# A change to a kernel

A Trainium2 kernel in raw Bass. Each change is traced through the code before it is run; then its result is given, and at the end why.

## The inputs

From the reference program:

~~~python
kernel_name = 'mk_dlrm_tower_d1_rec_r8_baf3f6'
~~~

The reference program's inputs, by name, type and shape:

~~~text
dense_ctx: float32 [512, 16]
ids: int32 [512, 39]
tbl_0: float32 [125000, 16]
tbl_1: float32 [1250, 16]
tbl_2: float32 [125000, 16]
tbl_3: float32 [125000, 16]
tbl_4: float32 [1000, 16]
tbl_5: float32 [1000, 16]
tbl_6: float32 [1000, 16]
tbl_7: float32 [12500, 16]
tbl_8: float32 [125000, 16]
tbl_9: float32 [125000, 16]
tbl_10: float32 [125000, 16]
tbl_11: float32 [1000, 16]
tbl_12: float32 [1250, 16]
tbl_13: float32 [12500, 16]
tbl_14: float32 [125000, 16]
tbl_15: float32 [125000, 16]
tbl_16: float32 [1000, 16]
tbl_17: float32 [1250, 16]
tbl_18: float32 [12500, 16]
tbl_19: float32 [1250, 16]
tbl_20: float32 [1250, 16]
tbl_21: float32 [1250, 16]
tbl_22: float32 [12500, 16]
tbl_23: float32 [125000, 16]
tbl_24: float32 [12500, 16]
tbl_25: float32 [12500, 16]
tbl_26: float32 [1000, 16]
tbl_27: float32 [1250, 16]
tbl_28: float32 [1000, 16]
tbl_29: float32 [12500, 16]
tbl_30: float32 [1000, 16]
tbl_31: float32 [1000, 16]
tbl_32: float32 [125000, 16]
tbl_33: float32 [125000, 16]
tbl_34: float32 [1000, 16]
tbl_35: float32 [1250, 16]
tbl_36: float32 [125000, 16]
tbl_37: float32 [12500, 16]
tbl_38: float32 [12500, 16]
W_top1: float32 [272, 512]
b_top1: float32 [512]
W_top2: float32 [512, 256]
b_top2: float32 [256]
W_top3: float32 [256, 1]
L0_rec_W0: float32 [128, 1521]
L0_rec_W1: float32 [128, 4992]
~~~

## The kernel

This version passes the check below. Parts that the changes do not touch are left out, as marked.

~~~python
from contextlib import ExitStack
import numpy as np
import concourse.bass as bass
from concourse import mybir
F32 = mybir.dt.float32
F32R = mybir.dt.float32r
I32 = mybir.dt.int32
ALU = mybir.AluOpType
ACT = mybir.ActivationFunctionType
P = 128
B, F, D, H = 512, 39, 16, 128
M1, M2, DENSE = 512, 256, 16
TILES = B // P
CB = 512 // D
COLS = P // CB
ALL = TILES * COLS
NG, GB = 4, 8
GF = F + 1
CHUNKS = 6
LEFT = F * (F + 1) // 2 - CHUNKS * P
STEPS = 4
SLOTS = COLS * STEPS
END = ALL * STEPS
SIZES = [125000, 1250, 125000, 125000, 1000, 1000, 1000, 12500, 125000, 125000, 125000, 1000, 1250, 12500,
         125000, 125000, 1000, 1250, 12500, 1250, 1250, 1250, 12500, 125000, 12500, 12500, 1000, 1250, 1000,
# ... lines 26 to 38 stand in the diff
LO = 64
ROWS = LO + F
# ... lines 41 to 53 stand in the diff
    return [p % 32 for p in range(96)] + [32 + (p % 7) for p in range(21)] + extra
def pair_tables():
    base = base_fields()
    want = [CHUNKS * base.count(v) + (v < LEFT) for v in range(F)]
    out = [{v} | {(v + s) % F for s in range(1, F // 2 + 1)} for v in range(F)]
    while True:
        over = [v for v in range(F) if len(out[v]) > want[v]]
# ... lines 61 to 83 left out
SPLIT_X_AT = {split_step(k): k for k in range(1, ALL)}
TURN_AT = {STEPS * (k + 1) + (1 if k + 2 <= LATE_COLS else 0): k for k in range(ALL)}
def t_uses():
    uses = [("base", 0)]
    for n in range(END + 1):
        if n in BASE_AT:
            uses.append(("base", BASE_AT[n]))
        if n in TURN_AT:
            uses.append(("xT", TURN_AT[n]))
    return uses
# ... lines 94 to 118 stand in the diff
        def sb(name, shape, dt=F32):
            return ctx.enter_context(nc.sbuf_tensor(name, shape, dt))
        def ps(name, shape):
# ... lines 122 to 139 stand in the diff
        ident_sb = sb("ident_sb", [P, P])
        base_sb = sb("base_sb", [P, 2, 512])
        prod = sb("prod", [P, STEPS, 2, 512])
        prod_hi = sb("prod_hi", [P, STEPS, 2, 512], F32R)
        prod_lo = sb("prod_lo", [P, LAST, 2, 512], F32R)
        w0_hi = sb("w0_hi", [P, CHUNKS + 1, H], F32R)
        w0_lo = sb("w0_lo", [P, CHUNKS, H], F32R)
        w1_sb = sb("w1_sb", [P, F, H])
        x1_sb = sb("x1_sb", [P, 2, 512])
        x1T_hi = sb("x1T_hi", [P, COLS, NG, H], F32R)
        x1T_lo = sb("x1T_lo", [P, COLS, NG, H], F32R)
        e_diag = [sb(f"e_diag{i}", [P, GB, NG, 2 * GF], F32R) for i in range(COLS)]
        gram_sb = sb("gram_sb", [P, GF, P])
        z1T = sb("z1T", [P, B])
        z2T = sb("z2T", [P, B])
        dense3_r = sb("dense3_r", [LROWS, B], F32R)
        wt1_sb = sb("wt1_sb", [P, 2, M1])
        wt1d3_r = sb("wt1d3_r", [LROWS, M1], F32R)
        wt2_sb = sb("wt2_sb", [P, M1 // P, M2])
# ... lines 159 to 179 stand in the diff
        dense3_sb, wt1d3_sb = z1T[0:LROWS, :], z2T[0:LROWS, :]
        wt1_hi, wt1_lo = prod_hi[:, 0, :, :], prod_lo[:, 0, :, :]
# ... lines 182 to 187 left out
        h1_lo = x1T_lo_flat[:, 0:4 * E].rearrange("p (k n) -> p k n", n=E)
# ... lines 189 to 194 left out
        sel_ps = [ps(f"sel_ps{i}", [P, 2, 512]) for i in range(2)]
        xt_pair = ps("xt_ps", [P, 2, 512])
        x1_ps, t_ps = xt_pair[:, 0, :], xt_pair[:, 1, :]
        gz_pair = ps("gz_ps", [P, 2, 512])
# ... lines 199 to 204 left out
        ids_in = sem("ids_in")
        index_ready = sem("index_ready")
        consts_in = sem("consts_in")
# ... lines 208 to 210 left out
        keys_in = sem("keys_in")
        small_a_in = sem("small_a_in")
        looked_up = [sem(f"looked_up{k}") for k in range(ALL)]
        small_stored = [sem(f"small_stored{t}") for t in range(TILES)]
        rows_stored = [sem(f"rows_stored{k}") for k in range(ALL)]
        x_in = [sem(f"x_in{i}") for i in range(BUFS)]
        x_small_in = [sem(f"x_small_in{i}") for i in range(BUFS)]
        rows_hi_done = sem("rows_hi_done")
        rows_lo_done = sem("rows_lo_done")
# ... lines 220 to 231 stand in the diff
        sel_ready = sem("sel_ready")
        w0_sum = sem("w0_sum")
# ... lines 234 to 236 left out
        emb_hi_done = sem("emb_hi_done")
        emb_lo_done = sem("emb_lo_done")
        emb_stored = sem("emb_stored")
# ... lines 240 to 248 left out
        diag_in = [sem(f"diag_in{i}") for i in range(COLS)]
# ... lines 250 to 270 left out
        y_out = sem("y_out")
        block = ctx.enter_context(nc.Block())
# ... lines 273 to 308 stand in the diff
                    sp.wait_ge(g_done, (t - 1) * SLOTS + NG * (c + 1))
                for k in range(GB):
# ... lines 311 to 383 stand in the diff
                return sel_r[0:ROWS, c * P:(c + 1) * P]
            def t_turn(use):
                if use != T_USES[0]:
                    pe.wait_ge(t_free, t_count(use) - 1)
            def base_rows(k):
# ... lines 389 to 392 left out
                nc.tensor.matmul(t_ps, selector(0), embT[:, k % 2, :], start=True, stop=True).then_inc(t_full, 1)
# ... lines 394 to 412 left out
            def main(n):
                k, s = divmod(n, STEPS)
                if n == 0:
                    pe.wait_ge(w0_ready, 1)
                if s == 0 and k > 0:
                    pe.wait_ge(x1_taken, k)
                pe.wait_ge(lo_done, n + 1)
                if s < LAST:
                    for a in range(2):
                        i = 2 * s + a
                        hi, lo = prod_hi[:, s, a, :], prod_lo[:, s, a, :]
                        nc.tensor.matmul(x1_ps, w0_hi[:, i, :], hi, start=(i == 0), stop=False)
                        nc.tensor.matmul(x1_ps, w0_hi[:, i, :], lo, start=False, stop=False)
                        mm = nc.tensor.matmul(x1_ps, w0_lo[:, i, :], hi, start=False, stop=False)
                else:
                    mm = nc.tensor.matmul(x1_ps, w0_hi[0:LROWS, CHUNKS, :], prod_hi[0:LROWS, s, 0, :],
                                          start=False, stop=True)
                mm.then_inc(main_done, 1)
            def gram(i):
                t, c, g = i // SLOTS, i // NG % COLS, i % NG
                if g == 0:
                    pe.wait_ge(t_free, t_count(("xT", i // NG)))
                    pe.wait_ge(diag_in[c], (t + 1) * 16 * GB)
                if i > 1:
                    pe.wait_ge(g_taken, i - 1)
                if t > 0 and (c, g) == (0, 1):
                    pe.wait_ge(z_taken, 2 * t)
                o = gz_ps[g % 2][:, 0:GB * GF].rearrange("p (b f) -> p b f", f=GF)
                e_hi, e_lo = e_diag[c][:, :, g, 0:GF], e_diag[c][:, :, g, GF:2 * GF]
                nc.tensor.matmul(o, x1T_hi[:, c, g, :], e_hi, start=True, stop=False)
                nc.tensor.matmul(o, x1T_hi[:, c, g, :], e_lo, start=False, stop=False)
                nc.tensor.matmul(o, x1T_lo[:, c, g, :], e_hi, start=False, stop=True).then_inc(g_done, 1)
            def layer2(t, j0, j1):
                if j0 == 0:
                    pe.wait_ge(g_taken, (t + 1) * SLOTS)
# ... lines 448 to 454 left out
            def tower1(m):
# ... lines 456 to 459 left out
                if m % 2 == 0:
                    pe.wait_ge(mult_done, END - 1 + m // 2)
                cols = slice(m * P, (m + 1) * P)
# ... lines 463 to 468 left out
            def tower2(m):
                if m == 0:
                    pe.wait_ge(wt_ready, 2)
                    pe.wait_ge(x1_taken, ALL)
                cols = slice(m * P, (m + 1) * P)
                for k in range(M1 // P):
                    pe.wait_ge(h1_lo_done, k + 1)
                    nc.tensor.matmul(h2_ps[m], wt2_hi[:, k, cols], h1_hi[:, k, :], start=(k == 0), stop=False)
                    nc.tensor.matmul(h2_ps[m], wt2_hi[:, k, cols], h1_lo[:, k, :], start=False, stop=False)
                    mm = nc.tensor.matmul(h2_ps[m], wt2_lo[:, k, cols], h1_hi[:, k, :], start=False,
                                          stop=(k == M1 // P - 1))
                mm.then_inc(h2_ps_done, 1)
            def eighth(pair, f):
# ... lines 482 to 506 stand in the diff
            def keep_busy(times, n):
                for _ in range(times):
                    nc.tensor.matmul(sel_ps[1][:, 0, 0:n], small_a[0:KEYS_A, 0:P], small_a[0:KEYS_A, 0:n],
# ... lines 510 to 523 stand in the diff
            for n in range(END):
                k, s = divmod(n, STEPS)
                if n in BASE_AT:
# ... lines 527 to 545 stand in the diff
                gram(i)
                if i % 2 == 1:
                    tower1(i // 2 - 28)
            layer2(TILES - 1, 0, F)
            pe.wait_ge(tower_in, 5 * 16)
            tower2(0)
            pe.wait_ge(z_taken, 2 * TILES)
            for m in range(M1 // P):
                o = h1_late_ps[:, m * P:(m + 1) * P]
                cols = slice(m * P, (m + 1) * P)
# ... lines 556 to 576 left out
        def _(act):
            def copy(o, i):
                return nc.scalar.activation(o, i, ACT.Copy)
            def split_x(k):
                if k >= 2:
                    act.wait_ge(sel_done, STEPS * (k - 1))
                if k < DIRECT:
                    act.wait_ge(looked_up[k], 16 * PER_COL)
                    if k > 0:
# ... lines 586 to 611 stand in the diff
                    act.wait_ge(mult_done, STEPS * (k - 1))
                copy(base_sb[:, k % 2, :], t_ps).then_inc(t_free, 1)
            def take_x1T(k):
                act.wait_ge(t_full, t_count(("xT", k)))
                copy(x1T_hi[:, k % COLS, :, :].rearrange("p n h -> p (n h)"), t_ps).then_inc(xT_hi_done, 1)
            def products_hi(n):
# ... lines 618 to 621 left out
                if s < LAST:
                    copy(prod_hi[:, s, :, :], prod[:, s, :, :]).then_inc(hi_done, 1)
                else:
                    copy(prod_hi[0:LROWS, s, 0, :], prod[0:LROWS, s, 0, :]).then_inc(hi_done, 1)
            def take_x1(k):
                act.wait_ge(main_done, STEPS * (k + 1))
                copy(x1_sb[:, k % 2, :], x1_ps).then_inc(x1_taken, 1)
            def take_gram(i):
                act.wait_ge(g_done, i + 1)
                if i % SLOTS == 0 and i > 0:
                    act.wait_ge(z_taken, 2 * (i // SLOTS))
                b0 = i % SLOTS * GB
                copy(gram_sb[:, :, b0:b0 + GB].rearrange("p j b -> p b j"),
                     gz_ps[i % 2][:, 0:GB * GF].rearrange("p (b j) -> p b j", b=GB)).then_inc(g_taken, 1)
            def dense_high():
                act.wait_ge(dense_in, 2 * 16)
                copy(dense3_r[:, :], dense3_sb)
                copy(wt1d3_r[:, :], wt1d3_sb).then_inc(dense_hi_done, 1)
            def relu(o, i, bias):
                return nc.scalar.activation(o, i, ACT.Relu, bias=bias)
            def z_high():
                act.wait_ge(z_taken, 2 * (TILES - 1))
                copy(z_hi[:, 0, :], z1T[:, 0:E])
                copy(z_hi[:, 1, :], z2T[:, 0:E]).then_inc(z_hi_done, 1)
            def weights_high(i):
                if i == 0:
                    act.wait_ge(tower_in, 5 * 16)
                act.wait_ge(main_done, END - 3 + i)
                copy([wt1_hi, wt2_hi][i], [wt1_sb, wt2_sb][i][:, :, :]).then_inc(wt_hi_done, 1)
            def take_h1(m):
                if m == 0:
                    act.wait_ge(main_done, END)
                    act.wait_ge(lo_done, END)
                act.wait_ge(h1_ps_done, m + 1)
                relu(h1[:, m, :], h1_ps[m], b1_sb[:, m:m + 1])
                relu(h1_hi[:, m, :], h1_ps[m], b1_sb[:, m:m + 1]).then_inc(h1_hi_done, 1)
            def zero_diag(i):
# ... lines 659 to 685 stand in the diff
                k, s = divmod(n, STEPS)
                if n + 1 < END:
# ... lines 688 to 690 left out
                if n > 0:
                    for i in grams(n - 1):
                        take_gram(i)
                if n in BASE_AT:
                    take_base(BASE_AT[n])
                if n - 1 in TURN_AT:
# ... lines 697 to 715 stand in the diff
            take_h1(1)
            take_h1(2)
# ... lines 718 to 731 left out
            copy(y_sb, y_ps).then_inc(y_done, 1)
        @block.vector
        def _(dve):
            def subtract(o, whole, hi):
                return nc.vector.tensor_tensor(o, whole, hi, ALU.subtract)
            def split_x(k):
                if k < DIRECT:
                    dve.wait_ge(rows_hi_done, k + 1)
# ... lines 740 to 761 stand in the diff
                if s == 0:
                    dve.wait_ge(t_free, t_count(("base", k)))
                if n >= STEPS:
                    dve.wait_ge(hi_done, n - STEPS + 1)
                if s < LAST:
                    base = base_sb[:, k % 2, :].unsqueeze(1).to_broadcast([P, 2, 512])
                    nc.vector.tensor_tensor(prod[:, s, :, :], sel_ps[s % 2][:, :, :], base,
                                            ALU.mult).then_inc(mult_done, 1)
                else:
                    nc.vector.tensor_tensor(prod[0:LROWS, s, 0, :], sel_ps[s % 2][0:LROWS, 0, :],
                                            base_sb[0:LROWS, k % 2, :], ALU.mult).then_inc(mult_done, 1)
# ... lines 773 to 783 left out
            def take_x1T(k):
                dve.wait_ge(xT_hi_done, k + 1)
                subtract(x1T_lo[:, k % COLS, :, :].rearrange("p n h -> p (n h)"), t_ps,
                         x1T_hi[:, k % COLS, :, :].rearrange("p n h -> p (n h)").bitcast(F32)).then_inc(t_free, 1)
            def take_z(t):
                dve.wait_ge(g_taken, (t + 1) * SLOTS)
                done = slice(t * P, (t + 1) * P)
                nc.vector.tensor_copy(z1T[:, done], gram_sb[:, F, :]).then_inc(z_taken, 1)
                dve.wait_ge(z_done, t + 1)
                nc.vector.tensor_copy(z2T[:, done], z_ps[:, 0:P]).then_inc(z_taken, 1)
# ... lines 794 to 798 left out
            def z_low():
                dve.wait_ge(z_hi_done, 1)
                subtract(z_lo[:, 0, :], z1T[:, 0:E], z_hi[:, 0, :].bitcast(F32))
                subtract(z_lo[:, 1, :], z2T[:, 0:E], z_hi[:, 1, :].bitcast(F32)).then_inc(z_ready, 1)
            def weights_low(i):
                dve.wait_ge(wt_hi_done, i + 1)
                subtract([wt1_lo, wt2_lo][i], [wt1_sb, wt2_sb][i][:, :, :],
                         [wt1_hi, wt2_hi][i].bitcast(F32)).then_inc(wt_ready, 1)
            def h1_low(m):
# ... lines 808 to 852 stand in the diff
            subtract(w0_lo[:, :, :].rearrange("p k h -> p (k h)"), w0a_sb[:, 0:n],
                     w0_hi[:, 0:CHUNKS, :].rearrange("p k h -> p (k h)").bitcast(F32))
            subtract(w0_hi[64:96, CHUNKS, :], w0a_sb[64:96, n:n + H],
# ... lines 856 to 860 left out
            for n in range(END):
                k, s = divmod(n, STEPS)
                if n + 2 < END:
                    multiply(n + 2)
                if n + 1 < END:
                    products_lo(n + 1)
                if n in SPLIT_X_AT:
# ... lines 868 to 882 stand in the diff
                    dense_low()
            weights_low(0)
            z_low()
            take_x1T(ALL - 1)
# ... lines 887 to 889 left out
            take_z(TILES - 1)
def kernel(**inputs):
# ... lines 892 to 895 left out
    sel = np.zeros((SEL_ROWS, CHUNKS + 2, P), np.float32)
    rows = np.arange(P)
# ... lines 898 to 905 left out
    w0a = np.zeros((P, CHUNKS + 1, H), w0.dtype)
    w0b = np.zeros((P, CHUNKS + 1, H), w0.dtype)
    for p, c, i, j in ([(p, c, base[p], partner[c][p]) for c in range(CHUNKS) for p in range(P)]
                       + [(p, CHUNKS, i, j) for p, i, j in left_rows]):
        w0a[p, c] = w0[:, i * F + j]
        if i != j:
            w0b[p, c] = w0[:, j * F + i]
    dense, wt1 = np.asarray(inputs["dense_ctx"]), np.asarray(inputs["W_top1"])
    dense3, wt1d3 = np.zeros((LROWS, B), dense.dtype), np.zeros((LROWS, M1), wt1.dtype)
    for r in (0, 32, 64):
        dense3[r:r + DENSE] = dense.T
# ... lines 917 to 937 stand in the diff
        "sel": sel.reshape(SEL_ROWS, -1),
        "ident": np.eye(P, dtype=np.float32),
        "w0a": w0a.reshape(P, -1),
        "w0b": w0b.reshape(P, -1),
        "w1": w1,
        "wt1": wt1,
        "wt1d3": wt1d3,
        "wt2": np.asarray(inputs["W_top2"]),
        "wt3": np.asarray(inputs["W_top3"]).reshape(M2 // P, P).T,
# ... lines 947 to 954 left out
    build(nc, out=out, **aps)
    r = run_bass_kernel_spmd(nc, [{f"{n}_dram": a for n, a in arrays.items()}], core_ids=[0])
    return r.results[0]["y_dram"].reshape(B, 1)
~~~

## The check

Each version is built for the chip and then run in the instruction-level simulator with its race detector on. The run must end, and the outputs must be finite and agree with the reference within bounds. A version can fail by a data race, a semaphore race, a deadlock, NaN or inf, wrong values, a read of memory that it has not written, or a refusal by the build. The simulator fills memory that was never written with NaN and refuses most reads of bytes that still belong to an earlier tile.

## Change 1, to the kernel above

~~~diff
--- before.py
+++ after.py
@@ -26,13 +26,14 @@
          12500, 1000, 1000, 125000, 125000, 1000, 1250, 125000, 12500, 12500]
 ROWS_A, SPAN_A = 1000, 8
 KEYS_A = ROWS_A // SPAN_A
-NS = 7
+NS = 8
 NL = F - NS
+WIDE = [NL + 1] + [NL] * (TILES - 1)
 FIELDS_A = [f for f in range(F) if SIZES[f] == ROWS_A][0:NS]
 ORDER = [f for f in range(F) if f not in FIELDS_A] + FIELDS_A
 WA = SPAN_A * D
-LOOKUPS = B * NL // P
-PER_COL = LOOKUPS // ALL
+LOOKUPS = sum(WIDE)
+PER_COL = WIDE[0] // COLS
 LAST = STEPS - 1
 E = B - P
 LROWS = 96
@@ -41,13 +42,14 @@
 SEL_ROWS = 112
 BUFS = 3
 DIRECT = BUFS
-PER = P // NL
+PER = P // WIDE[0]
 MARKS = 2 + SPAN_A + 1
-G_START = [14, 13, 12, 11]
-G_STEPS = [(0, 2), (2, 3), (3, 5), (5, 6), (6, 8), (8, 10), (10, 11), (11, 13), (13, 14), (14, 16)]
-G_LAST = [(0, 2), (2, 4), (4, 6), (6, 8), (8, 10)]
+PIECES = [(t, f) for t in range(TILES) for f in range(WIDE[t] - NL, NS)]
+G_START = [14, 14, 14, 12]
+G_SPREAD = [(0, 2), (2, 3), (3, 5), (5, 6), (6, 8), (8, 10), (10, 11), (11, 13), (13, 14), (14, 16)]
+G_DENSE = [(i, i + 2) for i in range(0, 16, 2)]
+G_STEPS = [G_SPREAD, G_SPREAD, G_DENSE, G_DENSE[0:4]]
 Z_STEPS = 5
-SPLIT_AT = 10
 LATE_COLS = 6
 def base_fields():
     extra = list(range(LEFT, LEFT + P - 3 * F))
@@ -94,25 +96,34 @@
 T_USES = t_uses()
 def t_count(use):
     return T_USES.index(use) + 1
+def lookups_of(k):
+    t, c = divmod(k, COLS)
+    first = sum(WIDE[0:t])
+    return first + c * PER_COL, first + min((c + 1) * PER_COL, WIDE[t])
+def rows_at(t):
+    return sum(WIDE[0:t]) * P * D
+SPLITS = {10: (0, 0, P), 26: (1, 0, P), 42: (2, 0, P), 54: (3, 0, P // 2), 58: (3, P // 2, P)}
+HOT_AT = {2: 2, 6: 3}
+def splits_done(t, p):
+    return list(SPLITS.values()).index((t, p, P if t < TILES - 1 or p > 0 else P // 2)) + 1
 def grams(n):
     for t in range(TILES):
         i = n - t * SLOTS - G_START[t]
-        pattern = G_STEPS if t < TILES - 1 else G_LAST
-        if 0 <= i < len(pattern):
-            return [t * SLOTS + g for g in range(*pattern[i])]
+        if 0 <= i < len(G_STEPS[t]):
+            return [t * SLOTS + g for g in range(*G_STEPS[t][i])]
     return []
 def layer2_at(n):
     for t in range(TILES - 1):
-        i = n - t * SLOTS - G_START[t] - len(G_STEPS)
+        i = n - t * SLOTS - G_START[t] - len(G_STEPS[t])
         if 0 <= i < Z_STEPS:
             return t, i * F // Z_STEPS, (i + 1) * F // Z_STEPS
     return None
 def z_tile(n):
     for t in range(TILES - 1):
-        if n == t * SLOTS + G_START[t] + len(G_STEPS) + Z_STEPS:
+        if n == t * SLOTS + G_START[t] + len(G_STEPS[t]) + Z_STEPS:
             return t
     return None
-def build(nc, small_ids, ids, first_rows, keys, tables_a, marks, dense3, sel, ident, w0a, w0b, w1, wt1, wt1d3, wt2, wt3, b1,
+def build(nc, small_ids, ids, keys, tables_a, marks, dense3, sel, ident, w0a, w0b, w1, wt1, wt1d3, wt2, wt3, b1,
           b2, tables, out):
     ctx = ExitStack()
     with ctx:
@@ -122,18 +133,17 @@
             return ctx.enter_context(nc.psum_tensor(name, shape, F32))
         def sem(name):
             return ctx.enter_context(nc.semaphore(name))
-        rows_dram = nc.dram_tensor("rows_dram", (B, NL, D), F32, kind="Internal")
+        rows_dram = nc.dram_tensor("rows_dram", (LOOKUPS, P, D), F32, kind="Internal")
         small_dram = nc.dram_tensor("small_dram", (B, NS, D), F32, kind="Internal")
         e_dram = nc.dram_tensor("e_dram", (B, D, 2 * GF), F32, kind="Internal")
-        ids_sb = sb("ids_sb", [P, LOOKUPS], I32)
-        first_sb = sb("first_sb", [P, 1], I32)
+        ids_sb = sb("ids_sb", [P, 2 * LOOKUPS], I32)
         index_sb = sb("index_sb", [P, LOOKUPS], I32)
         rows_sb = sb("rows_sb", [P, LOOKUPS, D])
         rows_hi = sb("rows_hi", [P, PER_COL, D], F32R)
         rows_lo = sb("rows_lo", [P, PER_COL, D], F32R)
         x_f = sb("x_f", [F, BUFS, 512])
         embT = sb("embT", [ROWS, 2, 512], F32R)
-        emb_rows = sb("emb_rows", [P, NL * D])
+        emb_rows = sb("emb_rows", [P, WIDE[0] * D])
         emb_small = sb("emb_small", [P, TILES, NS * D])
         emb_split = sb("emb_split", [P, D, 2 * GF])
         sel_r = sb("sel_r", [SEL_ROWS, (CHUNKS + 2) * P], F32R)
@@ -159,21 +169,22 @@
         wt3_sb = sb("wt3_sb", [P, M2 // P])
         b1_sb = sb("b1_sb", [P, M1 // P])
         b2_sb = sb("b2_sb", [P, M2 // P])
-        marks_sb = sb("marks_sb", [P, MARKS])
-        small_ids_sb = sb("small_ids_sb", [P, TILES * NS], I32)
-        place = sb("place", [P, TILES * NS], I32)
+        marks_sb = sb("marks_sb", [P, MARKS + NS])
+        small_ids_sb = sb("small_ids_sb", [P, len(PIECES)], I32)
+        place = sb("place", [P, len(PIECES)], I32)
         keys_sb = x1_sb[0:NS, 0, :].bitcast(I32)
-        keys_r, rows_r = embT[0:NS, 0, :], embT[0:NS, 1, 0:NS]
         gram_flat = gram_sb[:, :, :].rearrange("p j b -> p (j b)")
         y_sb = gram_flat[0:1, 0:B]
         small_a = gram_flat[:, 0:NS * WA]
         picked = gram_flat[:, NS * WA:2 * NS * WA]
-        mask_sb = gram_flat[:, 2 * NS * WA:2 * NS * WA + TILES * NS * SPAN_A].rearrange("p (f a) -> p f a", a=SPAN_A)
+        mask_sb = gram_flat[:, 2 * NS * WA:2 * NS * WA + len(PIECES) * SPAN_A].rearrange("p (f a) -> p f a", a=SPAN_A)
         x1T_hi_flat = x1T_hi[:, :, :, :].rearrange("p c n h -> p (c n h)")
         x1T_lo_flat = x1T_lo[:, :, :, :].rearrange("p c n h -> p (c n h)")
+        keys_r, pick_r = x1T_hi_flat[0:NS, 0:512], x1T_lo_flat[0:NS, 0:NS]
         prod_lo_flat = prod_lo[:, :, :, :].rearrange("p s a n -> p (s a n)")
-        hot = [prod_lo_flat[0:KEYS_A, i * NS * P:(i + 1) * NS * P] for i in range(3)] + [x1T_hi_flat[0:KEYS_A, 0:NS * P]]
-        apart = base_sb[0:KEYS_A, :, :].rearrange("p a n -> p (a n)")[:, 0:NS * P]
+        hot = [prod_lo_flat[0:KEYS_A, 0:NS * P], prod_lo_flat[0:KEYS_A, NS * P:2 * NS * P],
+               x1T_hi_flat[0:KEYS_A, 2 * 512:], x1T_hi_flat[0:KEYS_A, 2 * 512:]]
+        apart = x1T_lo_flat[0:KEYS_A, 2 * 512:]
         w0a_sb = prod[:, 0, :, :].rearrange("p a n -> p (a n)")[:, 0:(CHUNKS + 1) * H]
         w0b_sb = prod[:, 1, :, :].rearrange("p a n -> p (a n)")[:, 0:(CHUNKS + 1) * H]
         sel_sb = prod[0:SEL_ROWS, 2, :, :].rearrange("p a n -> p (a n)")
@@ -220,12 +231,11 @@
         x_hi_done = sem("x_hi_done")
         x_lo_done = sem("x_lo_done")
         emb_in = sem("emb_in")
-        rows_ready = sem("rows_ready")
+        pick_ready = sem("pick_ready")
         keys_ready = sem("keys_ready")
         spread_done = sem("spread_done")
-        hot_even_done = sem("hot_even_done")
+        hot_done = sem("hot_done")
         apart_done = sem("apart_done")
-        hot_odd_done = sem("hot_odd_done")
         found_done = sem("found_done")
         picked_done = sem("picked_done")
         small_done = sem("small_done")
@@ -273,36 +283,44 @@
         @block.sync
         def _(sp):
             def store_small(t):
+                first = WIDE[t] - NL
                 sp.wait_ge(small_done, t + 1)
-                sp.dma_start(small_dram[t * P:(t + 1) * P, :, :], emb_small[:, t, :].rearrange("p (f d) -> p f d", d=D)
-                             ).then_inc(small_stored[t], 16)
+                sp.dma_start(small_dram[t * P:(t + 1) * P, first:, :],
+                             emb_small[:, t, first * D:].rearrange("p (f d) -> p f d", d=D)).then_inc(small_stored[t], 16)
             def store_rows(k):
-                sp.wait_ge(looked_up[k], 16 * PER_COL)
-                sp.dma_start(bass.AP(rows_dram, k * CB * NL * D, [[D, P], [P * D, PER_COL], [1, D]]),
-                             rows_sb[:, k * PER_COL:(k + 1) * PER_COL, :]).then_inc(rows_stored[k], 16)
-            def load_x(k):
+                first, end = lookups_of(k)
+                sp.wait_ge(looked_up[k], 16 * (end - first))
+                sp.dma_start(rows_dram[first:end, :, :].rearrange("l p d -> p l d"), rows_sb[:, first:end, :]
+                             ).then_inc(rows_stored[k], 16)
+            def load_small(k):
                 t, cols = k // COLS, slice(k * CB, (k + 1) * CB)
                 if k >= BUFS:
                     sp.wait_ge(x_lo_done, k - BUFS + 1)
                 sp.wait_ge(small_stored[t], 16)
-                sp.dma_start(x_f[NL:F, k % BUFS, :].rearrange("f (s d) -> f s d", d=D),
-                             small_dram[cols, :, :].rearrange("s f d -> f s d")).then_inc(x_small_in[k % BUFS], 16)
-                if k >= DIRECT:
-                    sp.wait_ge(rows_stored[k], 16)
-                    sp.dma_start(x_f[0:NL, k % BUFS, :].rearrange("f (s d) -> f s d", d=D),
-                                 rows_dram[cols, :, :].rearrange("s f d -> f s d")).then_inc(x_in[k % BUFS], 16)
-            def load_emb(t):
-                for k in range(t * COLS, (t + 1) * COLS):
+                sp.dma_start(x_f[WIDE[t]:F, k % BUFS, :].rearrange("f (s d) -> f s d", d=D),
+                             small_dram[cols, WIDE[t] - NL:, :].rearrange("s f d -> f s d")
+                             ).then_inc(x_small_in[k % BUFS], 16)
+            def load_x(k):
+                t, c = divmod(k, COLS)
+                n = WIDE[t]
+                sp.wait_ge(rows_stored[k], 16)
+                for f0, f1 in ((0, 16), (16, n)):
+                    rows = bass.AP(rows_dram, rows_at(t) + (c * CB * n + f0) * D, [[D, f1 - f0], [n * D, CB], [1, D]])
+                    sp.dma_start(x_f[f0:f1, k % BUFS, :].rearrange("f (s d) -> f s d", d=D), rows
+                                 ).then_inc(x_in[k % BUFS], 16)
+            def load_emb(t, p0, p1):
+                n = WIDE[t]
+                for k in range(t * COLS + p0 // CB, t * COLS + p1 // CB):
                     sp.wait_ge(rows_stored[k], 16)
                 if t > 0:
                     sp.wait_ge(emb_lo_done, 2 * t)
-                sp.dma_start(emb_rows[:, :], rows_dram[t * P:(t + 1) * P, :, :].rearrange("s f d -> s (f d)")
-                             ).then_inc(emb_in, 16)
-            def store_emb(t):
-                sp.wait_ge(emb_lo_done, 2 * (t + 1))
-                sp.dma_start(e_dram[t * P:(t + 1) * P, :, :], emb_split[:, :, :]).then_inc(emb_stored, 16)
+                rows = bass.AP(rows_dram, rows_at(t) + p0 * n * D, [[n * D, p1 - p0], [1, n * D]])
+                sp.dma_start(emb_rows[p0:p1, 0:n * D], rows).then_inc(emb_in, 16)
+            def store_emb(t, p0, p1):
+                sp.wait_ge(emb_lo_done, 2 * splits_done(t, p0))
+                sp.dma_start(e_dram[t * P + p0:t * P + p1, :, :], emb_split[p0:p1, :, :]).then_inc(emb_stored, 16)
             def diagonals(t, c):
-                sp.wait_ge(emb_stored, 16 * (t + 1))
+                sp.wait_ge(emb_stored, 16 * splits_done(t, c * CB // (P // 2) * (P // 2) if t == TILES - 1 else 0))
                 if t == 0:
                     sp.wait_ge(diag_zero, c + 1)
                 else:
@@ -311,73 +329,76 @@
                     rows = e_dram[t * P + c * CB:t * P + (c + 1) * CB, :, :].rearrange("(g k) d f -> k d g f", k=GB)
                     sp.dma_start(e_diag[c][k * D:(k + 1) * D, k, :, :].bitcast(F32), rows[k, :, :, :]
                                  ).then_inc(diag_in[c], 16)
+            def bring(k):
+                store_rows(k)
+                load_small(k)
+                load_x(k)
             def load_w1(i):
                 sp.dma_start(w1_sb[:, i * 13:(i + 1) * 13, :], w1[:, i * 13:(i + 1) * 13, :]).then_inc(w1_in, 16)
             sp.dma_start(ids_sb[:, :], ids).then_inc(ids_in, 16)
-            sp.dma_start(first_sb[:, :], first_rows).then_inc(ids_in, 16)
             sp.dma_start(keys_sb, keys).then_inc(keys_in, 16)
             sp.dma_start(marks_sb[:, :], marks).then_inc(keys_in, 16)
+            sp.dma_start(small_a, tables_a).then_inc(small_a_in, 16)
             sp.dma_start(small_ids_sb[:, :], small_ids).then_inc(keys_in, 16)
-            sp.dma_start(ident_sb[:, :], ident).then_inc(keys_in, 16)
-            sp.dma_start(small_a, tables_a).then_inc(small_a_in, 16)
             sp.dma_start(w0a_sb, w0a).then_inc(consts_in, 16)
             sp.dma_start(w0b_sb, w0b).then_inc(consts_in, 16)
             sp.dma_start(sel_sb, sel).then_inc(consts_in, 16)
+            sp.dma_start(ident_sb[:, :], ident).then_inc(consts_in, 16)
             store_small(0)
-            load_x(0)
+            load_small(0)
             store_small(1)
-            store_small(2)
+            store_rows(0)
+            load_small(1)
             sp.dma_start(dense3_sb, dense3).then_inc(dense_in, 16)
             sp.dma_start(wt1d3_sb, wt1d3).then_inc(dense_in, 16)
-            store_rows(0)
+            load_small(2)
             load_w1(0)
-            load_x(1)
             store_rows(1)
             load_w1(1)
-            store_small(3)
-            load_x(2)
             store_rows(2)
             load_w1(2)
-            store_rows(3)
-            load_x(3)
-            load_emb(0)
-            store_rows(4)
-            load_x(4)
+            store_small(2)
+            bring(3)
+            load_emb(0, 0, P)
             sp.dma_start(wt1_sb[:, :, :], wt1[0:2 * P, :].rearrange("(k p) n -> p k n", p=P)).then_inc(tower_in, 16)
             sp.dma_start(wt2_sb[:, :, :], wt2.rearrange("(k p) n -> p k n", p=P)).then_inc(tower_in, 16)
             sp.dma_start(wt3_sb[:, :], wt3).then_inc(tower_in, 16)
             sp.dma_start(b1_sb[:, :], b1).then_inc(tower_in, 16)
             sp.dma_start(b2_sb[:, :], b2).then_inc(tower_in, 16)
-            for t in range(TILES):
+            store_small(3)
+            for t in range(TILES - 1):
                 k = COLS * (t + 1)
-                store_emb(t)
+                store_emb(t, 0, P)
+                bring(k)
                 diagonals(t, 0)
                 diagonals(t, 1)
-                if t < TILES - 1:
-                    store_rows(k + 1)
-                    load_x(k + 1)
+                bring(k + 1)
+                if t == TILES - 2:
+                    load_emb(t + 1, 0, P // 2)
                 diagonals(t, 2)
                 diagonals(t, 3)
-                if t < TILES - 1:
-                    store_rows(k + 2)
-                    load_x(k + 2)
-                    store_rows(k + 3)
-                    load_x(k + 3)
-                    load_emb(t + 1)
-                if t < TILES - 2:
-                    store_rows(k + 4)
-                    load_x(k + 4)
+                bring(k + 2)
+                if t == TILES - 2:
+                    store_emb(t + 1, 0, P // 2)
+                    diagonals(t + 1, 0)
+                bring(k + 3)
+                load_emb(t + 1, P // 2 if t == TILES - 2 else 0, P)
+            diagonals(TILES - 1, 1)
+            store_emb(TILES - 1, P // 2, P)
+            diagonals(TILES - 1, 2)
+            diagonals(TILES - 1, 3)
             sp.wait_ge(y_done, 1)
             sp.dma_start(out, y_sb).then_inc(y_out, 16)
             sp.wait_ge(y_out, 16)
         @block.gpsimd
         def _(pool):
             pool.wait_ge(index_ready, 1)
-            for i in range(LOOKUPS):
-                pool.indirect_dma_start(
-                    rows_sb[:, i, :], None, tables,
-                    bass.IndirectOffsetOnAxis(ap=index_sb[:, i:i + 1], axis=0),
-                ).then_inc(looked_up[i // PER_COL], 16)
+            for k in range(ALL):
+                for i in range(*lookups_of(k)):
+                    pool.indirect_dma_start(
+                        rows_sb[:, i, :], None, tables,
+                        bass.IndirectOffsetOnAxis(ap=index_sb[:, i:i + 1], axis=0),
+                    ).then_inc(looked_up[k], 16)
         @block.tensor
         def _(pe):
             def selector(c):
@@ -482,25 +503,20 @@
                 return pair[:, f // 4, f % 4 * P:(f % 4 + 1) * P]
             def spread(t, pair):
                 if t == 0:
-                    pe.wait_ge(rows_ready, 1)
+                    pe.wait_ge(pick_ready, 1)
                     pe.wait_ge(keys_ready, 3)
-                elif t == 3:
-                    pe.wait_ge(apart_done, 1)
-                for f in range(NS):
-                    row = rows_r[:, f:f + 1].to_broadcast([NS, KEYS_A])
+                elif t > 1:
+                    pe.wait_ge(picked_done, t if t == 3 else 1)
+                for f in range(WIDE[t] - NL, NS):
+                    row = pick_r[:, f:f + 1].to_broadcast([NS, KEYS_A])
                     mm = nc.tensor.matmul(eighth(pair, f)[0:KEYS_A, :], row, keys_r[:, t * P:(t + 1) * P],
                                           start=True, stop=True)
                 mm.then_inc(spread_done, 1)
             def find(t, pair):
-                if t % 2 == 0:
-                    pe.wait_ge(hot_even_done, t // 2 + 1)
-                else:
-                    pe.wait_ge(hot_odd_done, t // 2 + 1)
+                pe.wait_ge(hot_done, t + 1)
                 if t == 0:
                     pe.wait_ge(small_a_in, 16)
-                elif t == 3:
-                    pe.wait_ge(picked_done, 1)
-                for f in range(NS):
+                for f in range(WIDE[t] - NL, NS):
                     mm = nc.tensor.matmul(eighth(pair, f), hot[t][:, f * P:(f + 1) * P].bitcast(F32),
                                           small_a[0:KEYS_A, f * WA:(f + 1) * WA], start=True, stop=True)
                 mm.then_inc(found_done, 1)
@@ -510,14 +526,10 @@
                                      start=True, stop=True)
             spread(0, sel_ps[0])
             spread(1, sel_ps[1])
-            spread(2, xt_pair)
             find(0, gz_pair)
             find(1, sel_ps[0])
-            find(2, xt_pair)
-            spread(3, sel_ps[1])
-            find(3, gz_pair)
-            keep_busy(2, 512)
-            pe.wait_ge(picked_done, 3)
+            keep_busy(3, 512)
+            pe.wait_ge(picked_done, 2)
             base_rows(0)
             for n in range(3):
                 partners(n)
@@ -527,19 +539,22 @@
                     base_rows(BASE_AT[n])
                 if n + 3 < END:
                     partners(n + 3)
-                if s > 0:
-                    main(n)
+                main(n)
+                if n + 1 in HOT_AT:
+                    spread(HOT_AT[n + 1], gz_pair)
+                if n - 1 in HOT_AT:
+                    find(HOT_AT[n - 1], gz_pair)
                 for i in grams(n):
                     gram(i)
                 if layer2_at(n):
                     layer2(*layer2_at(n))
-                if s == 0:
-                    main(n)
                 if n in TURN_AT:
                     transpose_x1(TURN_AT[n])
-            for i in range(58, 60):
-                gram(i)
+            gram(56)
+            gram(57)
             transpose_x1(ALL - 1)
+            gram(58)
+            gram(59)
             tower1(0)
             tower1(1)
             for i in range(60, 64):
@@ -586,26 +601,25 @@
                         act.wait_ge(rows_lo_done, k)
                     copy(rows_hi[:, :, :], rows_sb[:, k * PER_COL:(k + 1) * PER_COL, :]).then_inc(rows_hi_done, 1)
                     act.wait_ge(rows_hi_done, k + 1)
-                    to = embT[0:NL, k % 2, :].rearrange("f (l j d) -> f l j d", j=PER, d=D)
+                    to = embT[0:WIDE[0], k % 2, :].rearrange("f (l j d) -> f l j d", j=PER, d=D)
                     for j in range(PER):
-                        copy(to[:, :, j, :], rows_hi[j * NL:(j + 1) * NL, :, :].bitcast(F32))
+                        copy(to[:, :, j, :], rows_hi[j * WIDE[0]:(j + 1) * WIDE[0], :, :].bitcast(F32))
                     act.wait_ge(x_small_in[k % BUFS], 16 * (k // BUFS + 1))
-                    copy(embT[NL:F, k % 2, :], x_f[NL:F, k % BUFS, :]).then_inc(x_hi_done, 1)
+                    copy(embT[WIDE[0]:F, k % 2, :], x_f[WIDE[0]:F, k % BUFS, :]).then_inc(x_hi_done, 1)
                 else:
                     act.wait_ge(x_small_in[k % BUFS], 16 * (k // BUFS + 1))
-                    act.wait_ge(x_in[k % BUFS], 16 * (k // BUFS))
+                    act.wait_ge(x_in[k % BUFS], 2 * 16 * (k // BUFS))
                     copy(embT[0:F, k % 2, :], x_f[:, k % BUFS, :]).then_inc(x_hi_done, 1)
-            def split_emb(t, p):
-                if p == 0:
-                    act.wait_ge(emb_in, 16 * (t + 1))
-                    if t > 0:
-                        act.wait_ge(emb_stored, 16 * t)
-                    copy(emb_split[:, :, 0:NL].bitcast(F32R), emb_rows[:, :].rearrange("p (f d) -> p d f", d=D)
-                         ).then_inc(emb_hi_done, 1)
-                else:
-                    act.wait_ge(small_done, t + 1)
-                    copy(emb_split[:, :, NL:F].bitcast(F32R), emb_small[:, t, :].rearrange("p (f d) -> p d f", d=D)
-                         ).then_inc(emb_hi_done, 1)
+            def split_emb(t, p0, p1):
+                n, rows = WIDE[t], slice(p0, p1)
+                act.wait_ge(emb_in, 16 * splits_done(t, p0))
+                if t > 0:
+                    act.wait_ge(emb_stored, 16 * t)
+                copy(emb_split[rows, :, 0:n].bitcast(F32R), emb_rows[rows, 0:n * D].rearrange("p (f d) -> p d f", d=D)
+                     ).then_inc(emb_hi_done, 1)
+                act.wait_ge(small_done, t + 1)
+                copy(emb_split[rows, :, n:F].bitcast(F32R),
+                     emb_small[rows, t, (n - NL) * D:].rearrange("p (f d) -> p d f", d=D)).then_inc(emb_hi_done, 1)
             def take_base(k):
                 act.wait_ge(t_full, t_count(("base", k)))
                 if k >= 2:
@@ -659,27 +673,25 @@
                 nc.scalar.activation(e_diag[i][:, :, :, :].rearrange("p b g f -> p (b g f)"),
                                      marks_sb[:, 2:3].to_broadcast([P, NG * GB * 2 * GF]), ACT.Copy,
                                      scale=0.0).then_inc(diag_zero, 1)
-            def hot_odd(t, pair):
+            def hot_act(t, pair):
                 act.wait_ge(spread_done, t + 1)
                 if t > 1:
-                    act.wait_ge(hot_odd_done, t // 2)
-                found = pair[0:KEYS_A, :, :].rearrange("k a n -> k (a n)")[:, 0:NS * P]
+                    act.wait_ge(found_done, t)
+                found = pair[0:KEYS_A, :, :].rearrange("k a n -> k (a n)")
                 nc.scalar.activation(apart, found, ACT.Abs, bias=marks_sb[0:KEYS_A, 0:1]).then_inc(apart_done, 1)
-                act.wait_ge(apart_done, t // 2 + 1)
-                nc.scalar.activation(hot[t], apart, ACT.Relu, scale=-1.0,
-                                     bias=marks_sb[0:KEYS_A, MARKS - 1:MARKS]).then_inc(hot_odd_done, 1)
-            act.wait_ge(keys_in, 4 * 16)
-            copy(rows_r, ident_sb[0:NS, 0:NS]).then_inc(rows_ready, 1)
+                act.wait_ge(apart_done, t)
+                nc.scalar.activation(hot[t], apart.bitcast(F32), ACT.Relu, scale=-1.0,
+                                     bias=marks_sb[0:KEYS_A, MARKS - 1:MARKS]).then_inc(hot_done, 1)
+            act.wait_ge(keys_in, 3 * 16)
+            copy(pick_r, marks_sb[0:NS, MARKS:]).then_inc(pick_ready, 1)
             nc.scalar.activation(embT[32:LO, :, :], marks_sb[32:LO, 2:3].unsqueeze(2).to_broadcast([LO - 32, 2, 512]),
                                  ACT.Copy, scale=0.0)
-            hot_odd(1, sel_ps[1])
-            hot_odd(3, sel_ps[1])
-            act.wait_ge(consts_in, 3 * 16)
+            hot_act(1, sel_ps[1])
+            act.wait_ge(consts_in, 4 * 16)
             copy(sel_r[:, :], sel_sb).then_inc(sel_ready, 1)
             act.wait_ge(w0_sum, 1)
             copy(w0_hi[:, :, :].rearrange("p k h -> p (k h)"), w0a_sb).then_inc(w0_hi_done, 1)
             split_x(0)
-            zero_diag(0)
             take_base(0)
             products_hi(0)
             for n in range(END):
@@ -697,19 +709,22 @@
                     take_x1T(TURN_AT[n - 1])
                 if s == LAST:
                     take_x1(k)
-                if n % SLOTS == SPLIT_AT:
-                    split_emb(n // SLOTS, 0)
-                    split_emb(n // SLOTS, 1)
-                if n < 3:
-                    zero_diag(n + 1)
+                if n in HOT_AT:
+                    hot_act(HOT_AT[n], gz_pair)
+                if n in SPLITS:
+                    split_emb(*SPLITS[n])
+                if n in (3, 5, 7, 9):
+                    zero_diag((n - 3) // 2)
                 if n == 4:
                     dense_high()
                 if n == END - 2:
                     weights_high(0)
                     z_high()
-            for i in grams(END - 1) + [58, 59]:
+            for i in grams(END - 1) + [56, 57]:
                 take_gram(i)
             take_x1T(ALL - 1)
+            take_gram(58)
+            take_gram(59)
             take_h1(0)
             for i in range(60, 64):
                 take_gram(i)
@@ -740,22 +755,25 @@
                     subtract(rows_lo[:, :, :], rows_sb[:, k * PER_COL:(k + 1) * PER_COL, :], rows_hi[:, :, :].bitcast(F32)
                              ).then_inc(rows_lo_done, 1)
                     dve.wait_ge(rows_lo_done, k + 1)
-                    to = embT[LO:LO + NL, k % 2, :].rearrange("f (l j d) -> f l j d", j=PER, d=D)
+                    to = embT[LO:LO + WIDE[0], k % 2, :].rearrange("f (l j d) -> f l j d", j=PER, d=D)
                     for j in range(PER):
-                        nc.vector.tensor_copy(to[:, :, j, :], rows_lo[j * NL:(j + 1) * NL, :, :].bitcast(F32))
+                        nc.vector.tensor_copy(to[:, :, j, :], rows_lo[j * WIDE[0]:(j + 1) * WIDE[0], :, :].bitcast(F32))
                     dve.wait_ge(x_hi_done, k + 1)
-                    subtract(embT[LO + NL:ROWS, k % 2, :], x_f[NL:F, k % BUFS, :], embT[NL:F, k % 2, :].bitcast(F32)
+                    subtract(embT[LO + WIDE[0]:ROWS, k % 2, :], x_f[WIDE[0]:F, k % BUFS, :], embT[WIDE[0]:F, k % 2, :].bitcast(F32)
                              ).then_inc(x_lo_done, 1)
                 else:
                     dve.wait_ge(x_hi_done, k + 1)
                     subtract(embT[LO:ROWS, k % 2, :], x_f[:, k % BUFS, :], embT[0:F, k % 2, :].bitcast(F32)
                              ).then_inc(x_lo_done, 1)
-            def split_emb(t, p):
-                first, end = ((0, NL), (NL, F))[p]
-                whole = emb_rows[:, :] if p == 0 else emb_small[:, t, :]
-                dve.wait_ge(emb_hi_done, 2 * t + p + 1)
-                subtract(emb_split[:, :, GF + first:GF + end], whole.rearrange("p (f d) -> p d f", d=D),
-                         emb_split[:, :, first:end]).then_inc(emb_lo_done, 1)
+            def split_emb(t, p0, p1):
+                n, rows, done = WIDE[t], slice(p0, p1), 2 * splits_done(t, p0)
+                dve.wait_ge(emb_hi_done, done - 1)
+                subtract(emb_split[rows, :, GF:GF + n], emb_rows[rows, 0:n * D].rearrange("p (f d) -> p d f", d=D),
+                         emb_split[rows, :, 0:n]).then_inc(emb_lo_done, 1)
+                dve.wait_ge(emb_hi_done, done)
+                subtract(emb_split[rows, :, GF + n:GF + F],
+                         emb_small[rows, t, (n - NL) * D:].rearrange("p (f d) -> p d f", d=D),
+                         emb_split[rows, :, n:F]).then_inc(emb_lo_done, 1)
             def multiply(n):
                 k, s = divmod(n, STEPS)
                 dve.wait_ge(sel_done, n + 1)
@@ -808,45 +826,47 @@
                 dve.wait_ge(h1_hi_done, m + 1)
                 subtract(h1_lo[:, m, :], h1[:, m, :], h1_hi[:, m, :].bitcast(F32)).then_inc(h1_lo_done, 1)
             def index():
-                dve.wait_ge(ids_in, 2 * 16)
-                nc.vector.tensor_tensor(index_sb[:, :], ids_sb[:, :], first_sb[:, :].to_broadcast([P, LOOKUPS]),
+                dve.wait_ge(ids_in, 16)
+                nc.vector.tensor_tensor(index_sb[:, :], ids_sb[:, 0:LOOKUPS], ids_sb[:, LOOKUPS:],
                                         ALU.add).then_inc(index_ready, 1)
             def keys_and_masks():
-                dve.wait_ge(keys_in, 4 * 16)
+                dve.wait_ge(keys_in, 3 * 16)
                 nc.vector.tensor_scalar(keys_sb, keys_sb, -SPAN_A, None, ALU.bitwise_and).then_inc(keys_ready, 1)
                 nc.vector.tensor_scalar(place[:, :], small_ids_sb[:, :], SPAN_A - 1, None, ALU.bitwise_and
                                         ).then_inc(keys_ready, 1)
                 dve.wait_ge(keys_ready, 2)
                 nc.vector.tensor_copy(keys_r, keys_sb).then_inc(keys_ready, 1)
-                a = place[:, :].unsqueeze(2).to_broadcast([P, TILES * NS, SPAN_A])
-                b = marks_sb[:, 2:2 + SPAN_A].unsqueeze(1).to_broadcast([P, TILES * NS, SPAN_A])
+                a = place[:, :].unsqueeze(2).to_broadcast([P, len(PIECES), SPAN_A])
+                b = marks_sb[:, 2:2 + SPAN_A].unsqueeze(1).to_broadcast([P, len(PIECES), SPAN_A])
                 nc.vector.tensor_tensor(mask_sb, a, b, ALU.is_equal).then_inc(keys_ready, 1)
-            def hot_even(t, pair):
-                dve.wait_ge(spread_done, t + 1)
-                nc.vector.tensor_scalar(hot[t], pair[0:KEYS_A, :, :].rearrange("k a n -> k (a n)")[:, 0:NS * P],
-                                        marks_sb[0:KEYS_A, 1:2], None, ALU.is_equal).then_inc(hot_even_done, 1)
+            def hot_first(pair):
+                first = (WIDE[0] - NL) * P
+                dve.wait_ge(spread_done, 1)
+                nc.vector.tensor_scalar(hot[0][:, first:], pair[0:KEYS_A, :, :].rearrange("k a n -> k (a n)")[:, first:],
+                                        marks_sb[0:KEYS_A, 1:2], None, ALU.is_equal).then_inc(hot_done, 1)
             def pick(t, pair):
                 dve.wait_ge(found_done, t + 1)
                 dve.wait_ge(keys_ready, 4)
                 if t > 0:
                     dve.wait_ge(small_done, t)
-                found = pair[:, :, :].rearrange("p a n -> p (a n)")[:, 0:NS * WA]
-                masks = mask_sb[:, t * NS:(t + 1) * NS, :].unsqueeze(2).to_broadcast([P, NS, D, SPAN_A])
-                nc.vector.tensor_tensor(picked.rearrange("p (f d a) -> p f d a", d=D, a=SPAN_A),
+                first, end = WIDE[t] - NL, NS
+                m, n = PIECES.index((t, first)), end - first
+                found = pair[:, :, :].rearrange("p a n -> p (a n)")[:, first * WA:]
+                keep = picked[:, 0:n * WA]
+                masks = mask_sb[:, m:m + n, :].unsqueeze(2).to_broadcast([P, n, D, SPAN_A])
+                nc.vector.tensor_tensor(keep.rearrange("p (f d a) -> p f d a", d=D, a=SPAN_A),
                                         found.rearrange("p (f d a) -> p f d a", d=D, a=SPAN_A), masks, ALU.mult
                                         ).then_inc(picked_done, 1)
                 dve.wait_ge(picked_done, t + 1)
-                nc.vector.tensor_reduce(emb_small[:, t, :], picked.rearrange("p (f a) -> p f a", a=SPAN_A),
+                nc.vector.tensor_reduce(emb_small[:, t, first * D:], keep.rearrange("p (f a) -> p f a", a=SPAN_A),
                                         mybir.AxisListType.X, ALU.add).then_inc(small_done, 1)
             index()
             keys_and_masks()
-            hot_even(0, sel_ps[0])
-            hot_even(2, xt_pair)
+            hot_first(sel_ps[0])
             pick(0, gz_pair)
+            dve.wait_ge(consts_in, 4 * 16)
+            nc.vector.tensor_tensor(w0a_sb, w0a_sb, w0b_sb, ALU.add).then_inc(w0_sum, 1)
             pick(1, sel_ps[0])
-            dve.wait_ge(consts_in, 3 * 16)
-            nc.vector.tensor_tensor(w0a_sb, w0a_sb, w0b_sb, ALU.add).then_inc(w0_sum, 1)
-            pick(2, xt_pair)
             split_x(0)
             dve.wait_ge(w0_hi_done, 1)
             n = CHUNKS * H
@@ -868,15 +888,15 @@
                     split_x(SPLIT_X_AT[n])
                 if n - 1 in TURN_AT:
                     take_x1T(TURN_AT[n - 1])
+                if n - 2 in HOT_AT:
+                    pick(HOT_AT[n - 2], gz_pair)
                 if n == 1:
-                    pick(3, gz_pair)
                     nc.vector.tensor_copy(emb_split[:, :, F:GF],
                                           marks_sb[:, MARKS - 1:MARKS].unsqueeze(1).to_broadcast([P, D, 1]))
                     nc.vector.tensor_copy(emb_split[:, :, GF + F:],
                                           marks_sb[:, 2:3].unsqueeze(1).to_broadcast([P, D, 1]))
-                if n % SLOTS == SPLIT_AT:
-                    split_emb(n // SLOTS, 0)
-                    split_emb(n // SLOTS, 1)
+                if n in SPLITS:
+                    split_emb(*SPLITS[n])
                 if z_tile(n) is not None:
                     take_z(z_tile(n))
                 if n == 5:
@@ -917,21 +937,25 @@
         wt1d3[r:r + DENSE] = wt1[2 * P:]
     w1 = np.asarray(inputs["L0_rec_W1"]).reshape(H, H, F)[:, :, ORDER].transpose(1, 2, 0)
     ids = np.asarray(inputs["ids"])[:, ORDER]
-    wide, small = ids[:, 0:NL], ids[:, NL:]
-    per = P // NL
-    first = np.cumsum([0] + [SIZES[f] for f in ORDER[0:NL - 1]])
+    first = np.cumsum([0] + [SIZES[f] for f in ORDER[0:WIDE[0] - 1]]).astype(ids.dtype)
+    at, plus, small_ids = [], [], []
+    for t, n in enumerate(WIDE):
+        rows = ids[t * P:(t + 1) * P]
+        at.append(rows[:, 0:n].reshape(n, P).T)
+        plus.append(np.tile(first[0:n], (P, 1)).reshape(n, P).T)
+        small_ids.append(rows[:, n:])
     tables_a = np.zeros((P, NS, D, SPAN_A), np.float32)
     for i, f in enumerate(FIELDS_A):
         tables_a[0:KEYS_A, i] = np.asarray(inputs[f"tbl_{f}"]).reshape(KEYS_A, SPAN_A, D).transpose(0, 2, 1)
-    marks = np.zeros((P, MARKS), np.float32)
+    marks = np.zeros((P, MARKS + NS), np.float32)
     marks[:, 0], marks[:, 1], marks[:, 2:2 + SPAN_A] = -SPAN_A * np.arange(P), SPAN_A * np.arange(P), np.arange(SPAN_A)
     marks[:, MARKS - 1] = 1
+    marks[0:NS, MARKS:] = np.eye(NS)
     arrays = {
-        "small_ids": small.reshape(TILES, P, NS).transpose(1, 0, 2).reshape(P, -1),
-        "ids": wide.reshape(LOOKUPS, per, NL).transpose(1, 2, 0).reshape(P, LOOKUPS),
-        "first_rows": np.tile(first, per).reshape(P, 1).astype(ids.dtype),
-        "keys": small.T,
-        "tables": np.concatenate([np.asarray(inputs[f"tbl_{f}"]) for f in ORDER[0:NL]]),
+        "small_ids": np.concatenate(small_ids, axis=1),
+        "ids": np.concatenate(at + plus, axis=1),
+        "keys": ids[:, NL:].T,
+        "tables": np.concatenate([np.asarray(inputs[f"tbl_{f}"]) for f in ORDER[0:WIDE[0]]]),
         "tables_a": tables_a.reshape(P, -1),
         "marks": marks,
         "dense3": dense3,
~~~

### Trace

1. Hunks in the diff's order.
 - Constants: NS 7→8, NL 31, WIDE=[32,31,31,31], LOOKUPS 125, PER_COL 8, PER 4; new PIECES (7+8+8+8=31), gram schedules, SPLITS, HOT_AT.
 - `build`: `rows_dram` becomes (LOOKUPS,P,D). `ids_sb` doubles. `keys_r`, `pick_r`, `hot[2]`, `hot[3]` and `apart` move into `x1T_hi`/`x1T_lo`.
 - Semaphores: `rows_ready` becomes `pick_ready`; `hot_even_done` and `hot_odd_done` merge into `hot_done`.
 - sync: `store_rows`, `load_small`, `load_x`, half-tile `load_emb`/`store_emb`, new order.
 - gpsimd: lookups per column.
 - tensor: `spread`/`find` for tiles 2 and 3 move into the main loop on `gz_pair`; tail grams are reordered.
 - scalar: `split_emb` halves, `hot_act`, `zero_diag` steps. vector: `hot_first`, `pick`, `split_emb`.
 - host: ids, marks and tables follow.

2. Lookup layout. The host's `rows[:, 0:n].reshape(n, P).T` puts flat row s*n+f at lookup l, partition p with l*128+p. `rows_dram[first:end]` keeps that order. Tile 0 has n=32, so p%32 is the field and s=4l+p//32; `rows_hi[j*WIDE[0]:...]` starts at 0, 32, 64, 96, and `to` takes l=0..7, j=0..3. The tail copy starts at partition 32, its low half at 96. For the DVE subtract both SBUF inputs start at 32, the same quadrant. The layout agrees.

3. Column stores against loads. For t=1, column c reads flat rows 992c to 992(c+1), while the stores cover 1024c to min(1024(c+1), 3968). Does c=1 need bytes of column 0's store? Yes, 992..1023; `load_x(4)` has already waited on `rows_stored[4]` earlier in the same queue. At c=3 the read ends at 3968 and seven lookups end there too. `store_rows` waits 16*(end-first), here 112, which is what gpsimd posts.

4. `x_in`: two DMAs per column give 32, and scalar waits `2 * 16 * (k // BUFS)`. For k=3 that is 32 on `x_in[0]`. The next use of that buffer, k=6, first waits `x_lo_done` 4, so no later DMA can fill the count. Closed.

5. Embedding halves. `splits_done` gives 1,2,3 for tiles 0..2, then 4 for (3,0) and 5 for (3,64). Could `load_emb(3,64,P)` help meet the wait of 64 on `emb_in`? Between the two loads stands `store_emb(3,0,P//2)`, which waits `emb_lo_done` 8, reached only after scalar passed that wait. For `emb_stored`, `diagonals(3,0)` waits 64 before the fifth store. `load_emb(3,0,64)` reads up to row 1984; columns 12 and 13 store up to 2048. Closed.

6. Sync order. `bring(4)` now follows `store_emb(0)`, whose split is at n=10, and `bring(15)` follows `store_emb(3,0)`, split at n=54. Both need the scalar and vector `split_x(k)` to come after 4k-6. `split_step` is among the lines left out, so a cycle is neither shown nor excluded.

7. Grams. Tile 0 runs at n=14..23, layer 2 at 24..28, z at 29; tile 1 at 30..39, 40..44, 45; tile 2 at 46..53, 54..58, 59; tile 3 at 60..63 with 48..55, then 56..63 in the tail. Does a transpose overwrite an `x1T` column still needed? Tile 2 column 0 is read at 46 and 47, and turn 12 is at 52; column 2 is read at 50 and 51, and turn 14 is at 60. In the tail, scalar takes 56 and 57, then x1T of column 15, then 58 and 59, matching the tensor queue's order. No circular wait appears there.

8. Borrowed `x1T` areas. `keys_r` and `pick_r` lie in column 0, last read by `spread(3, gz_pair)` at tensor n=5. `transpose_x1(0)` comes later in that iteration, and scalar's overwrite waits for its `t_full`. `hot[3]` lies in columns 2 and 3, read at n=7, with turn 2 at 13. `hot[2]` and `hot[3]` share bytes; `act.wait_ge(found_done, t)` at t=3 demands find(2) first. Closed.

9. `gz_pair`. `spread(2)` waits `picked_done` 1 and `spread(3)` waits 3; only DVE increments that semaphore, in the order pick(0), 1, 2, 3. `gram(0)` at n=14 follows main(13), which waits `lo_done` 14, from DVE step 12, after pick(3) at DVE step 8. The Trainium skill's PSUM page calls the VectorE queue strict FIFO, so the bank and the `picked` area are free. Closed.

10. `hot_done` has two producers. DVE, in `hot_first`: `ALU.is_equal).then_inc(hot_done, 1)` after `dve.wait_ge(spread_done, 1)`. ScalarE, in `hot_act(1)`: the Relu `.then_inc(hot_done, 1)` after `spread_done` 2 and `apart_done` 1. The tensor queue's `find` runs `pe.wait_ge(hot_done, t + 1)`, so find(0) waits for 1 and reads `hot[0]`, which only DVE writes. Is scalar's increment ordered after DVE's?

11. Candidate orderings. In `hot_act`, `found_done` is waited only `if t > 1`, so not at t=1. `spread(1, sel_ps[1])` takes neither branch of `if t == 0` / `elif t > 1` and does not wait on DVE's hot. `apart_done` is scalar's own. Scalar's earlier `keys_in` wait concerns DMAs. `keys_ready` 3, which gates spread(0), comes from DVE before `hot_first`, with a mask instruction still between. So once both spreads are done, DVE's compare and scalar's Abs and Relu run independently. The architecture page of the Trainium skill says engines run in parallel and synchronize only through semaphores; none links these two.

12. Consequence. With scalar first, `hot_done` is 1 by scalar's increment, find(0) passes, and its matmul reads `prod_lo` bytes that DVE has not written. With DVE first the values are right. The removed `hot_even_done`/`hot_odd_done` pair gave each engine its own counter. find(1) waits for 2 and needs both, so it is sound; finds 2 and 3 are sound too, since their scalar increments follow `found_done` 2 and 3.

13. Remaining places. PIECES indexing: tile 0 starts at 0 with 7 entries and tile 1 at 7 with 8, as in the host's `small_ids`. `gram_flat` use ends at 2048+248=2296 of 5120. `eighth` reaches f=7, the end of the second bank. `keys_in` has three DMAs for 48 and `consts_in` four for 64. All agree.

14. Weighing. The `hot_done` fault is in the printed lines and is met at start-up, at find(0): a wait for 1 that either of two unordered increments can meet. On likely timing DVE arrives first, so the values alone might survive, but the race detector judges order. The unwritten `hot[0]` is the data side of the same fault. The possible cycle of step 6 would be met later. The forecast is a semaphore race on `hot_done`.

Verdict before the run: it fails with a semaphore race (chance of passing: 6 in 100).

### Result

The version failed with a semaphore race.

~~~text
SemaphoreRace: Activation (I-2113) increments semaphore 158:hot_done from 1 to 2 and is not ordered after PE (I-791)'s wait for it >= 1, which can be met by DVE (I-2717) (incremented it to 1) and also by this update: on hardware the wait may pass after either.
~~~

## Trying a fix

Steps 10 to 12 found this fault: Activation (I-2113) is the Relu of hot_act(1), PE (I-791) waits in find(0), and DVE (I-2717) is hot_first's compare. The Relu's increment of 158:hot_done must follow DVE's; a wait in hot_act supplies that and keeps the merged counter.

~~~diff
--- before.py
+++ after.py
@@ -681,4 +681,5 @@
                 nc.scalar.activation(apart, found, ACT.Abs, bias=marks_sb[0:KEYS_A, 0:1]).then_inc(apart_done, 1)
                 act.wait_ge(apart_done, t)
+                act.wait_ge(hot_done, t)
                 nc.scalar.activation(hot[t], apart.bitcast(F32), ACT.Relu, scale=-1.0,
                                      bias=marks_sb[0:KEYS_A, MARKS - 1:MARKS]).then_inc(hot_done, 1)
~~~

At t=1 the Relu now starts after DVE's increment, so find(0) can only count DVE's write. At t=2 and t=3 the added wait is already met through found_done. DVE's hot_first waits only on spread(0), which needs scalar's earlier pick_ready, so no cycle arises at start-up. The remaining risk is a second fault behind this one, chiefly the order of bring(4) and bring(15) against the left-out split_step, which the lines do not settle. Chance of passing: 84 in 100.

The patched version deadlocked.

~~~text
DeadlockException: Deadlock detected!
simulate(): machine quiescent with 12 timeline(s) still parked — deadlock:
  Core 0: DVE waits for ACT, ACT waits for SP, SP waits for DVE.
  Core 0: DVE is stuck at I-2980 (TensorTensor, kernel.py:752): x_hi_done (Sem152) is 8 and must be >= 9. ACT I-2353 (Activation, kernel.py:594) would add 1, but comes 1 instruction after I-2352, where ACT is stuck; 7 more instructions would add to it.
  Core 0: ACT is stuck at I-2352 (EventSemaphore, just before kernel.py:594): x_small_in2 (Sem149) is 32 and must be >= 48. SP I-190 (DMACopy, kernel.py:300) would add 16, but comes 3 instructions after I-185, where SP is stuck; 2 more instructions would add to it.
[cut]
~~~

### A second try, on top of the first

The run shows the first fault gone; the possible cycle of step 6, which it hid, now shows. DVE (I-2980) waits for x_hi_done 9, so split_x(8). ACT (I-2352) waits for x_small_in2 at 48, the third load of that buffer, load_small(8), SP I-190. SP is stuck at I-185, three instructions earlier. The report is cut before naming its semaphore; waiting for DVE just ahead of bring(8), it is most likely store_emb(1)'s emb_lo_done >= 4. That count comes from the split at step 26, so the left-out split_step(8) is likely no later. The change put bring(k) behind store_emb(t, 0, P). Columns 12 and, behind store_emb(3, 0, P // 2), 15 stand in the same spacing. A repair must issue these loads first; none needs the embedding stores.

~~~diff
--- before.py
+++ after.py
@@ -369,6 +369,6 @@
             for t in range(TILES - 1):
                 k = COLS * (t + 1)
+                bring(k)
                 store_emb(t, 0, P)
-                bring(k)
                 diagonals(t, 0)
                 diagonals(t, 1)
@@ -379,8 +379,8 @@
                 diagonals(t, 3)
                 bring(k + 2)
+                bring(k + 3)
                 if t == TILES - 2:
                     store_emb(t + 1, 0, P // 2)
                     diagonals(t + 1, 0)
-                bring(k + 3)
                 load_emb(t + 1, P // 2 if t == TILES - 2 else 0, P)
             diagonals(TILES - 1, 1)
~~~

bring waits on looked_up, x_lo_done of column k-3, small_stored and rows_stored, all met before the embedding split in question, so the cycle opens for columns 8, 12 and 15. The second half of load_emb(3) stays behind store_emb(3, 0), which keeps the emb_in order, and no count changes. The remaining risk is a late fault in the tail or in values, since the run stopped about halfway through the columns. Chance of passing: 84 in 100.

The patched version passed the check.

The pass confirms that the two patches together cure both faults; the patched version was not run on a chip. Two "must" claims are too strong: an increment after find(0)'s wait, or earlier embedding splits, could also serve. The deadlocked run already reached column 8, so moving `bring(4)` was not needed. Columns 12 and 15 were not tested alone. The report is cut before it names the wait on which SP was stuck, and `split_step` is among the lines left out. That the wait is the one in `store_emb(1)`, and that `split_step(8)` is no later than 26, is therefore inferred; the pass agrees with it.

## Why change 1 failed

The semaphore message names one half of the rule, the order after the wait; the first patch uses the other half. For a wait for at least a count, an increment that it did not count but that could meet it in place of one that it counted has to be ordered after the wait, or after the increments that it counted. Before the change, `hot_even_done` and `hot_odd_done` gave each engine its own counter.

The deadlock has another rule: a queue runs its waits in order, so a load that an engine needs to reach a step may not stand behind a wait which that same step satisfies. Before the change, `load_x(k + 4)` stood at the end of the loop body, ahead of the next tile's `store_emb`.

A chip could be harmed by the first fault. The architecture page of the Trainium skill says that engines run in parallel and synchronize only through semaphores; if ScalarE finishes first, find(0) can read `hot[0]` before DVE has written it. Whether that order ever occurs on silicon was not run.

The trace in hindsight. Steps 10 to 12 decided the first result: they name the semaphore, the wait for 1, both producers and the missing link through `if t > 1`. One detail of step 1 is false: `hot[3]` does not move into `x1T_hi`, since it lay there before the change, at `x1T_hi_flat[0:KEYS_A, 0:NS * P]`, and only shifts to `2 * 512:`; nothing rests on it.

Step 6 saw the kind of the second fault and rightly left it open, but named only `bring(4)` and `bring(15)`. The same spacing holds for `bring(8)`, with the split at n=26, and for `bring(12)`, with the split at n=42. The deadlock came at column 8. Column 4 did not block that run, and column 15 was not reached, so no run shows its separate effect. The patched version moves all four.

To carry over. When two per-engine counters are merged into one, check for each wait on the merged counter whether another engine's increment can arrive unordered and meet it in place of the intended one. When a queue is reordered, check for every iteration, not only the first and last, that no load stands behind a wait that needs it.
